# A change to a kernel

A Trainium2 kernel in raw Bass. Each change is traced through the code before it is run; then its result is given, and at the end why.

## The inputs

From the reference program:

~~~python
kernel_name = 'mk_cond_seq_d2_seqx_r2_0f648b'
~~~

The reference program's inputs, by name, type and shape:

~~~text
x: float32 [8, 512, 512]
fside_BxS_0: float32 [8, 512]
cond_1024: float32 [8, 512]
L0_cond_Wq: float32 [512, 512]
L0_cond_bq: float32 [512]
L0_cond_Wk: float32 [512, 512]
L0_cond_bk: float32 [512]
L0_cond_Wv: float32 [512, 512]
L0_cond_bv: float32 [512]
L0_cond_W1: float32 [512, 2048]
L0_cond_b1: float32 [2048]
L0_cond_W2: float32 [2048, 512]
L0_cond_b2: float32 [512]
L0_cond_Wc: float32 [1024, 3072]
L0_cond_bc: float32 [3072]
L0_cond_ln1_g: float32 [512]
L0_cond_ln1_b: float32 [512]
L0_cond_ln2_g: float32 [512]
L0_cond_ln2_b: float32 [512]
L1_cond_norm1_g: float32 [512]
L1_cond_norm1_b: float32 [512]
L1_cond_Wq: float32 [512, 512]
L1_cond_Wk: float32 [512, 512]
L1_cond_Wv: float32 [512, 512]
L1_cond_Wo: float32 [512, 512]
L1_cond_norm2_g: float32 [512]
L1_cond_norm2_b: float32 [512]
L1_cond_W1: float32 [512, 2048]
L1_cond_W2: float32 [2048, 512]
L1_cond_ada_W: float32 [512, 3072]
L1_cond_ada_b: float32 [3072]
~~~

## The kernel

This version passes the check below. Parts that the changes do not touch are left out, as marked.

~~~python
from contextlib import ExitStack
import concourse.bass as bass
import numpy as np
from concourse import mybir
F32 = mybir.dt.float32
F32R = mybir.dt.float32r
ACT = mybir.ActivationFunctionType
ALU = mybir.AluOpType
AX = mybir.AxisListType
B, S, D = 8, 512, 512
P = 128
KC = D // P
TT = S // P
FF = 4 * D
FC = FF // P
H = 16
HD = D // H
HG = P // HD
EPS = 1e-5
SCALE0 = float(D) ** -0.5
SCALE1 = float(HD) ** -0.5
PA, PB, PC, PD = range(4)
TURN_TRANSPOSES = [KC, KC, KC + 3 * H, KC]
W_UNITS = [6, FC, 8, FC]
W_FIRST = [0, 6, 6 + FC, 14 + FC]
def seq(phase, n):
    return n + B * phase
def transposes_before(phase, n):
    return KC + sum([KC * B, KC * B, (KC + 3 * H) * B][:phase]) + TURN_TRANSPOSES[phase] * n
QKV_BANK = [4, 5, 6, 7] + 2 * [4, 5, 2, 3]
N_CONST = 21
LN_STEPS = 14
MOD_STEPS = 16
T_ORDER = [(0, 0), (0, 1), (0, 2), (1, 0), (1, 1)]
for _h in range(H):
    T_ORDER += [x for x in ((_h + 2, 0), (_h + 2, 1), (_h + 1, 2)) if x[0] < H]
T_USE = {x: i for i, x in enumerate(T_ORDER)}
def build(nc, a):
    ctx = ExitStack()
    with ctx:
        def sb(name, shape, dt=F32):
            return ctx.enter_context(nc.sbuf_tensor(name, shape, dt))
        def sem(name):
            return ctx.enter_context(nc.semaphore(name))
        R = sb("pe_operands", [P, 40960], F32R)
        W_SLOT = 2048
        def r(at, *shape):
            ap = R[:, at:at + int(np.prod(shape))]
            return ap if len(shape) == 1 else ap.rearrange("p (a b) -> p a b", b=shape[-1])
        XH, XL = r(32768, KC, S), r(34816, KC, S)
        A_W = [[r(W_SLOT * (2 * w + part), KC, D) for part in range(2)] for w in range(3)]
        A_QH, A_QL, A_KH, A_KL, A_VH, A_VL, A_PH, A_PL = [r(12288 + 2048 * i, 4, 512) for i in range(8)]
        SLOT_OF = {PB: [(j + 14) % FC for j in range(FC)], PD: list(range(FC))}
        def w_chunk(phase, j):
            base = W_SLOT * SLOT_OF[phase][j]
            return (r(base, KC, P), r(base + 1024, KC, P)), (r(base + 512, D), r(base + 1536, D))
        HH = [r(36864 + 1024 * i, 512) for i in range(4)]
        HL = [r(36864 + 1024 * i + 512, 512) for i in range(4)]
        C_W = [[r(W_SLOT * (2 * w + part), KC, D) for part in range(2)] for w in range(4)]
        VS = r(16384, TT, H * 96)
        VSH = VS.rearrange("p t (h c) -> p t h c", c=96)
        QS = [r(22528 + 384 * i, TT, 96) for i in range(2)]
        KS = [r(23296 + 384 * i, TT, 96) for i in range(2)]
        QT = [r(24064 + 1024 * i, S) for i in range(3)]
        KT = [r(24576 + 1024 * i, S) for i in range(3)]
        PTH = [r(at, TT, S) for at in (27136, 36864)]
        PTL = [r(at, TT, S) for at in (29184, 38912)]
        OTH = [XH[:, k] for k in range(KC - 1)] + [r(31232, S)]
        OTL = [XL[:, k] for k in range(KC - 1)] + [r(31744, S)]
        MM = sb("minus_max_r", [P, 3, TT], F32R)
        ID_R = sb("identity_r", [P, P], F32R)
        F = sb("work", [P, 12288])
        def f(at, *shape):
            ap = F[:, at:at + int(np.prod(shape))]
            return ap if len(shape) == 1 else ap.rearrange("p (a b) -> p a b", b=shape[-1])
        XLN, Y, XRES = f(0, TT, D), f(2048, KC, S), f(4096, TT, D)
        TMP = [f(6144, 512), f(6656, 512)]
        GATE = f(7168, 512)
        A_P = f(7680, TT, S)
        A_VT = [f(9728, 512), f(10240, 512)]
        BV = f(10752, 512)
        HID = [f(7680 + 512 * i, 512) for i in range(4)]
        B2 = f(9728, 512)
        KF, QF = XLN, Y
        PE = [f(7680 + 512 * i, 512) for i in range(TT)]
        OA = [f(9728, 512), f(10240, 512)]
        ROT = [f(10752, 512), f(11264, 512)]
        SLD = [F[64 * (i % 2):64 * (i % 2) + 64, 10752 + 512 * (i // 2):11264 + 512 * (i // 2)] for i in range(4)]
        RC = f(11776, 512)
        STAGE = sb("weight_stage", [P, 2, 1024])
        STAGE_W = [F[:, 4096 * i:4096 * (i + 1)] for i in range(2)]
        GROW, GBIAS = F[0:B, 8192:10240], F[0:B, 10240:12288]
        COND_ROWS = F[0:B, 0:1024]
        VEC_ROWS = F[0:104, 1024:1152]
        ID_F = sb("identity", [P, P])
        MINUS_HALF = sb("minus_half", [P, TT])
        COS, SIN = sb("cos", [P, TT, HD]), sb("sin", [P, TT, HD])
        CT = sb("cond_T", [P, 8, B])
        ST_ = sb("silu_T", [P, 4, B])
        SE = sb("silu_exp", [P, 4, B])
        VEC = sb("vectors_T", [P, 104])
        MOD = sb("mod_T", [P, 4, 4, B])
        LN_SCALE = sb("ln_scale", [P, 4, KC, B])
        LN_SHIFT = sb("ln_shift", [P, 4, KC, B])
        STATS = sb("bn_stats", [P, TT, 6])
        MV = sb("mean_var", [P, TT, 2])
        VEPS, RSTD = sb("var_eps", [P, TT]), sb("rstd", [P, TT])
        MX, NB, SM, RS = sb("row_max", [P, 4]), sb("minus_scaled_max", [P, 4]), sb("row_sum", [P, 4]), sb("row_sum_inv", [P, 4])
        DEN = sb("denominators", [P, 2, HG, S // P])
        DENI = sb("denominators_inv", [P, 2, HG, S // P])
        MX1 = sb("row_max_heads", [P, 3, TT])
        PS = ctx.enter_context(nc.psum_tensor("psum", [P, 8, 512], F32))
        VECQ, VECK, VECB1 = 80, 84, 88
        x_mid = [nc.dram_tensor(f"x_after_{c}", (B, S, D), F32, kind="Internal").ap() for c in "abc"]
        gates_d = nc.dram_tensor("gates", (4, B, D), F32, kind="Internal").ap()
        den_rows, inv_rows = (nc.dram_tensor(x, (2, HG, S), F32, kind="Internal").ap() for x in ("denominator_rows", "inverse_rows"))
        x_in = [a["x"], *x_mid]
        x_out = [*x_mid, a["out"]]
        def tokens(ap, n):
            return ap[bass.ds(n, 1)].rearrange("o (t p) d -> p (o t) d", p=P)
# ... lines 121 to 149 left out
        def since(eng, semaphore, value):
            if not isinstance(value, int) or value > 0:
                eng.wait_ge(semaphore, value)
        def operand_free(eng, phase, n, k):
            if phase == PC and k < KC - 1:
                since(eng, c_wok, (KC - 1) * n + k + 1)
            else:
                s, per = [(a_qkv, 12), (m_up[PB], FC), (c_qkv, 12), (m_up[PD], FC)][phase]
                since(eng, s, per * n + per)
        def transposes_c(n, h, what):
            return transposes_before(PC, n) + (T_USE[h, what] + 1 if h >= 0 else 0)
        def after(phase, n, last):
            if not last:
                return phase, n + 1
            return (phase + 1, 0) if phase < PD else None
        def over_sequences(eng, body, phase):
            body(phase, 0, True, False)
            with eng.Fori(1, B - 1) as n:
                body(phase, n, False, False)
            body(phase, B - 1, False, True)
        block = ctx.enter_context(nc.Block())
        @block.sync
        def _(sp):
# ... lines 173 to 211 left out
            def load_ln(phase, n):
                if phase > PA:
                    since(sp, stored, 16 * (seq(phase - 1, n) + 1))
                first = isinstance(n, int) and n == 0
                if phase == PC and not first:
                    sp.wait_ge(c_stack, 4 * H * n)
                elif phase == PD and first:
                    sp.wait_ge(c_stack, 4 * H * B)
                elif first:
# ... lines 221 to 224 left out
            def load_residual(phase, n):
                turn = seq(phase, n)
                since(sp, stored, 16 * turn)
                sp.dma_start(XRES, tokens(x_in[phase], n)).then_inc(res_ld, 16)
                sp.dma_start(GATE, gates_d[phase, bass.ds(n, 1), :].rearrange("o d -> (o d)").partition_broadcast(P)).then_inc(gate_ld, 16)
# ... lines 230 to 233 left out
            sp.wait_ge(gates_st, 16)
            load_residual(PA, 0)
            sp.dma_start(BV, a["bv"].partition_broadcast(P)).then_inc(row_ld, 16)
            def denominators(n, h):
                g, q = h // HG, h % HG
                sp.wait_ge(c_ocp, H * n + h + 1)
                sp.dma_start(den_rows[g % 2, q:q + 1, :], SLD[h % 4][32:33, :]).then_inc(c_den[q], 16)
                if q == HG - 1:
                    since(sp, c_deni, KC * n + g - 1)
                    for s_ in c_den:
                        sp.wait_ge(s_, 16 * (KC * n + g + 1))
                    sp.dma_start(DEN[:, g % 2], den_rows[g % 2].rearrange("q (p i) -> p q i", i=S // P)).then_inc(c_dencp, 16)
                    sp.wait_ge(c_deni, KC * n + g + 1)
                    sp.dma_start(inv_rows[g % 2].rearrange("q (p i) -> p q i", i=S // P), DENI[:, g % 2]).then_inc(c_denst, 16)
                    sp.wait_ge(c_denst, 16 * (KC * n + g + 1))
                    since(sp, c_on, KC * n + g)
                    for r_ in range(HG):
                        sp.dma_start(RC[HD * r_:HD * r_ + HD], inv_rows[g % 2, r_].partition_broadcast(HD)).then_inc(c_rcld, 16)
            def body(phase, n, first, last):
                if first and phase in (PB, PD):
                    for j in range(2, 6):
                        load_unit(W_FIRST[phase] + j)
                nxt = after(phase, n, last)
                if phase == PC:
                    for h in range(11):
                        denominators(n, h)
                if nxt:
                    load_ln(*nxt)
                if phase == PC:
                    for h in range(11, H):
                        denominators(n, h)
                if first and phase in (PB, PD):
                    for j in range(6, FC):
                        load_unit(W_FIRST[phase] + j)
                if last and phase < PD:
                    for j in range(8 if phase == PB else 2):
                        load_unit(W_FIRST[phase + 1] + j)
                sp.wait_ge(res_done, TT * (seq(phase, n) + 1))
                sp.dma_start(tokens(x_out[phase], n), XRES).then_inc(stored, 16)
                if nxt:
                    load_residual(*nxt)
                if last and phase == PA:
                    sp.dma_start(B2, a["b2"].partition_broadcast(P)).then_inc(row_ld, 16)
            for phase in range(4):
                over_sequences(sp, body, phase)
            sp.wait_ge(stored, 16 * 4 * B)
        @block.gpsimd
        def _(pool):
            pool.memset(ID_F[:], 0.0).then_inc(consts, 1)
            pool.memset(MINUS_HALF[:], -0.5).then_inc(consts, 1)
            pool.wait_ge(consts, 2)
            pool.affine_select(out=ID_F[:], in_=ID_F[:], compare_op=ALU.not_equal, fill=1.0, base=0,
                               pattern=[[-1, P]], channel_multiplier=1).then_inc(consts, 1)
            def rstd(turn):
                pool.wait_ge(ln_v, LN_STEPS * turn + 10)
                pool.tensor_tensor(RSTD[:], VEPS[:], MINUS_HALF[:], ALU.pow).then_inc(ln_rstd, 1)
            def add_residual(phase, n):
                turn = seq(phase, n)
                pool.wait_ge(res_ld, 16 * (turn + 1))
                for t in range(TT):
                    if phase == PB:
                        pool.wait_ge(gate_ld, 16 * (turn + 1))
                        pool.wait_ge(b_gelu, TT * n + t + 1)
                        pool.tensor_tensor(TMP[t % 2], TMP[t % 2], GATE, ALU.mult).then_inc(res_step, 1)
                        pool.wait_ge(res_step, TT * n + t + 1)
                    else:
                        pool.wait_ge(tmp_rdy, TT * (turn) + t + 1)
                    pool.tensor_tensor(XRES[:, t], XRES[:, t], TMP[t % 2], ALU.add).then_inc(res_done, 1)
            rstd(0)
            def plain_body(phase, n, first, last):
                nxt = after(phase, n, last)
                if nxt:
                    rstd(seq(*nxt))
                add_residual(phase, n)
            def c_body(phase, n, first, last):
                def rope(n, us):
                    for u in us:
                        dst = (QF, KF)[u // TT][:, u % TT]
                        pool.wait_ge(c_evac, 12 * n + u + 1)
                        pool.tensor_tensor(dst, dst, ROT[u % 2], ALU.add).then_inc(c_rope, 1)
                if first:
                    rope(n, range(TT))
                rope(n, range(TT, 2 * TT))
                for h in range(H):
                    for t in range(TT):
                        if t % 2 == 0:
                            pool.wait_ge(c_exp, 64 * n + TT * h + t + 1)
                        else:
                            pool.wait_ge(c_phd, 32 * n + 2 * h + t // 2 + 1)
                        pool.tensor_tensor(PTL[h % 2][:, t], PE[t], PTH[h % 2][:, t].bitcast(F32), ALU.subtract).then_inc(c_pl, 1)
                    if h == 14:
                        nxt = after(phase, n, last)
                        if nxt:
                            rstd(seq(*nxt))
                if not last:
                    rope(n + 1, range(TT))
                add_residual(phase, n)
            for phase in range(4):
                over_sequences(pool, c_body if phase == PC else plain_body, phase)
        @block.vector
        def _(dve):
            dve.wait_ge(consts, 3)
            dve.tensor_copy(ID_R[:], ID_F[:]).then_inc(idr_rdy, 1)
            dve.wait_ge(vec_done, 1)
            dve.tensor_copy(CT[:], PS[:, 0, 0:64].rearrange("p (k b) -> p k b", b=B)).then_inc(const_evac, 1)
            dve.tensor_copy(VEC[:], PS[:, 0, 64:168]).then_inc(const_evac, 1)
            dve.wait_ge(const_evac, 2)
            dve.wait_ge(silu_a, 1)
            dve.tensor_scalar(SE[:], SE[:], 1.0, None, ALU.add).then_inc(silu_a, 1)
            dve.wait_ge(silu_a, 2)
            dve.reciprocal(SE[:], SE[:]).then_inc(silu_a, 1)
            dve.wait_ge(silu_a, 3)
            dve.tensor_tensor(ST_[:], CT[:, 4:8], SE[:], ALU.mult).then_inc(const_evac, 1)
            def split_unit(u, dst_hi, dst_lo, w_count):
                slot = u % 2
                dve.wait_ge(w_ld[slot], w_count)
                dve.tensor_copy(dst_hi, STAGE[:, slot, :]).then_inc(w_split, 1)
                dve.wait_ge(w_split, 2 * u + 1)
                dve.tensor_tensor(dst_lo, STAGE[:, slot, :], dst_hi.bitcast(F32), ALU.subtract).then_inc(w_split, 1)
            arrived = []
            count = [0, 0]
            for u in range(sum(W_UNITS)):
                phase = max(p for p in range(4) if W_FIRST[p] <= u)
                count[u % 2] += 16 if phase in (PA, PC) else 32
                arrived.append(count[u % 2])
            def split_square(phase, j):
                u = W_FIRST[phase] + j
                base = W_SLOT * 2 * (j // 2) + 1024 * (j % 2)
                split_unit(u, R[:, base:base + 1024], R[:, base + W_SLOT:base + W_SLOT + 1024], arrived[u])
            def split_chunk(phase, j):
                u = W_FIRST[phase] + j
                base = W_SLOT * SLOT_OF[phase][j]
                split_unit(u, R[:, base:base + 1024], R[:, base + 1024:base + 2048], arrived[u])
            for j in range(2):
                split_square(PA, j)
            steps = 0
            for layer in range(2):
                dve.wait_ge(modw_done, 6 * layer + 6)
                for half in range(2):
                    v0 = ((1, 4), (0, 3))[layer][half]
                    bias = VEC[:, 24 * layer + 4 * v0:24 * layer + 4 * v0 + 8]
                    dst = MOD[:, 2 * half:2 * half + 2].rearrange("p v f b -> p (v f) b")
                    src = PS[:, 1 + layer, 64 * half:64 * half + 64].rearrange("p (v b) -> p v b", b=B)
                    since(dve, mod_steps, steps)
                    dve.tensor_tensor(dst, src, bias.unsqueeze(2).broadcast_to([P, 8, B]), ALU.add).then_inc(mod_steps, 1)
                    steps += 1
                dve.wait_ge(mod_steps, steps)
                for half in range(2):
                    ln = 2 * layer + half
                    m_g, m_b = ((MOD[:, 2 * half], MOD[:, 2 * half + 1]), (MOD[:, 2 * half + 1], MOD[:, 2 * half]))[layer]
                    gain = VEC[:, 48 + 8 * ln:52 + 8 * ln].unsqueeze(2).broadcast_to([P, KC, B])
                    offset = VEC[:, 52 + 8 * ln:56 + 8 * ln].unsqueeze(2).broadcast_to([P, KC, B])
                    dve.scalar_tensor_tensor(LN_SCALE[:, ln], m_g, 1.0, gain, ALU.add, ALU.mult).then_inc(mod_steps, 1)
                    dve.scalar_tensor_tensor(LN_SHIFT[:, ln], m_g, 1.0, offset, ALU.add, ALU.mult).then_inc(mod_steps, 1)
                    steps += 2
                    dve.wait_ge(mod_steps, steps)
                    dve.tensor_tensor(LN_SHIFT[:, ln], LN_SHIFT[:, ln], m_b, ALU.add).then_inc(mod_steps, 1)
                    steps += 1
                for half in range(2):
                    g = 2 * layer + half
                    dve.tensor_tensor(GROW[:, g * D:(g + 1) * D], PS[0:B, 3 + g, :], GBIAS[:, g * D:(g + 1) * D],
                                      ALU.add).then_inc(gate_evac, 1)
            assert steps == MOD_STEPS
            for j in range(2, 6):
                split_square(PA, j)
            def ln_stats(turn):
                dve.wait_ge(xln_ld, 16 * (turn + 1))
                since(dve, ln_v, LN_STEPS * turn)
                for t in range(TT):
                    dve.bn_stats(STATS[:, t], XLN[:, t]).then_inc(ln_v, 1)
                dve.wait_ge(ln_v, LN_STEPS * turn + 4)
                dve.memset(VEPS[:], EPS).then_inc(ln_v, 1)
                for t in range(TT):
                    dve.bn_aggr(MV[:, t], STATS[:, t]).then_inc(ln_v, 1)
                dve.wait_ge(ln_v, LN_STEPS * turn + 9)
                dve.tensor_tensor(VEPS[:], MV[:, :, 1], VEPS[:], ALU.add).then_inc(ln_v, 1)
            def ln_norm(turn):
                dve.wait_ge(ln_rstd, turn + 1)
                for t in range(TT):
                    dve.tensor_scalar(XLN[:, t], XLN[:, t], MV[:, t, 0:1], RSTD[:, t:t + 1], ALU.subtract, ALU.mult).then_inc(ln_v, 1)
            def split_x(turn):
                for k in range(KC):
                    dve.wait_ge(xh_rdy, KC * turn + k + 1)
                    dve.tensor_tensor(XL[:, k], Y[:, k], XH[:, k].bitcast(F32), ALU.subtract).then_inc(xl_rdy, 1)
            def tmp_free(turn, t):
                since(dve, res_done, TT * turn + t - 1)
            ln_stats(0)
            ln_norm(0)
            split_x(0)
            def a_body(phase, n, first, last):
                turn = seq(phase, n)
                nxt = after(phase, n, last)
                for u in range(2 * KC):
# ... lines 427 to 429 left out
                    dve.scalar_tensor_tensor(lo[:, k], PS[:, u % 4, :], VEC[:, vec + k:vec + k + 1], hi[:, k].bitcast(F32),
                                             ALU.add, ALU.subtract).then_inc(a_evac, 1)
                    if u == 2 and nxt:
                        ln_stats(seq(*nxt))
                    if u == 4 and nxt:
                        ln_norm(seq(*nxt))
                if first:
                    dve.wait_ge(row_ld, 16)
# ... lines 438 to 461 left out
                if nxt:
                    split_x(seq(*nxt))
                dve.wait_ge(gate_ld, 16 * (turn + 1))
                dve.wait_ge(a_rs, n + 1)
# ... lines 466 to 469 left out
            def mlp_body(phase, n, first, last):
                turn = seq(phase, n)
                nxt = after(phase, n, last)
                for j in range(FC):
                    if first and j + 2 < FC:
                        if j == 0:
                            dve.wait_ge(*((a_pv, TT * B) if phase == PB else (c_wo, TT * B)))
                        split_chunk(phase, j + 2)
                    dve.wait_ge(m_hi[phase], FC * n + j + 1)
                    dve.tensor_tensor(HL[j % 4], HID[j % 4], HH[j % 4].bitcast(F32), ALU.subtract).then_inc(m_lo[phase], 1)
                    if j == 7 and nxt:
                        ln_stats(seq(*nxt))
                    if j == 8 and nxt:
                        ln_norm(seq(*nxt))
                    if last and phase == PB and j >= 12:
                        if j == 12:
                            dve.wait_ge(m_down[PB], FC * n + 10)
                        for i in range(2):
                            split_square(PC, 2 * (j - 12) + i)
                if nxt:
                    split_x(seq(*nxt))
                if first and phase == PB:
                    dve.wait_ge(row_ld, 32)
                if phase == PD:
# ... lines 494 to 501 left out
            def c_body(phase, n, first, last):
                turn = seq(phase, n)
                nxt = after(phase, n, last)
                if first:
# ... lines 506 to 511 left out
                def rope(n, us):
                    for u in us:
                        t = u % TT
                        dst = (QF, KF)[u // TT][:, t].rearrange("p (h d) -> p h d", d=HD)
                        src = PS[:, QKV_BANK[u], :].rearrange("p (h d) -> p h d", d=HD)
                        rot = ROT[u % 2].rearrange("p (h d) -> p h d", d=HD)
                        dve.wait_ge(c_qkv, 12 * n + u + 1)
                        since(dve, c_rope, 8 * n + u - 1)
                        if u == 0:
                            since(dve, c_oadd, H * n)
                        dve.tensor_tensor(dst, src, COS[:, t].unsqueeze(1).broadcast_to([P, H, HD]), ALU.mult).then_inc(c_rot, 1)
                        dve.tensor_tensor(rot[:, :, 0:HD // 2], src[:, :, 1::2],
                                          SIN[:, t, 0:HD // 2].unsqueeze(1).broadcast_to([P, H, HD // 2]), ALU.mult).then_inc(c_rot, 1)
                        dve.wait_ge(c_rot, 16 * n + 2 * u + 2)
                        dve.tensor_tensor(rot[:, :, HD // 2:HD], src[:, :, 0::2],
                                          SIN[:, t, HD // 2:HD].unsqueeze(1).broadcast_to([P, H, HD // 2]), ALU.mult).then_inc(c_evac, 1)
                if first:
                    rope(n, range(TT))
                rope(n, range(TT, 2 * TT))
                def stack(h):
                    i = h % 2
                    dve.wait_ge(t_done, transposes_c(n, h - 2, 1))
                    cols = slice(h * HD, (h + 1) * HD)
                    halves = ((QF, QS[i], slice(0, 2), slice(64, 96)), (KF, KS[i], slice(0, 3, 2), slice(32, 64)))
                    for src, st, hi2, _ in halves:
                        out = st.rearrange("p t (c d) -> p t c d", d=HD)[:, :, hi2, :]
                        dve.tensor_copy(out, src[:, :, cols].unsqueeze(2).broadcast_to([P, TT, 2, HD])).then_inc(c_stack, 1)
                    for x, (src, st, _, lo) in enumerate(halves):
                        dve.wait_ge(c_stack, 4 * (H * n + h) + x + 1)
                        dve.tensor_tensor(st[:, :, lo], src[:, :, cols], st[:, :, 0:HD].bitcast(F32), ALU.subtract).then_inc(c_stack, 1)
                def maximum(h, s):
                    if s == 0:
                        since(dve, c_mm, H * n + max(h - 2, 0))
                    e = TT * h + s
                    dve.wait_ge(c_s, 64 * n + e + 1)
                    dve.reduce_max(MX1[:, h % 3, s:s + 1], PS[:, e % 2, :], AX.X).then_inc(c_max, 1)
                def minus_max(h):
                    dve.wait_ge(c_max, 64 * n + TT * h + TT)
                    dve.wait_ge(t_done, transposes_c(n, h - 3, 2))
                    dve.tensor_scalar(MM[:, h % 3], MX1[:, h % 3], -1.0, None, ALU.mult).then_inc(c_mm, 1)
                def sum_head(h):
                    g, q = h // HG, h % HG
                    if q == 0:
                        since(dve, c_ol, KC * n + g - 1)
                    dve.wait_ge(c_ocp, H * n + h + 1)
                    dve.tensor_tensor(OA[g % 2][HD * q:HD * (q + 1)], PS[64:96, 5, :], SLD[h % 4][0:HD], ALU.add).then_inc(c_oadd, 1)
                def invert(g):
                    dve.wait_ge(c_dencp, 16 * (KC * n + g + 1))
                    since(dve, c_denst, 16 * (KC * n + g - 1))
                    dve.reciprocal(DENI[:, g % 2], DEN[:, g % 2]).then_inc(c_deni, 1)
                def normalise(g):
                    dve.wait_ge(c_rcld, 64 * (KC * n + g + 1))
                    dve.wait_ge(c_oadd, H * n + HG * (g + 1))
                    dve.tensor_tensor(OA[g % 2], OA[g % 2], RC, ALU.mult).then_inc(c_on, 1)
                def low(g):
                    dve.wait_ge(c_oh, KC * n + g + 1)
                    dve.tensor_tensor(OTL[g], OA[g % 2], OTH[g].bitcast(F32), ALU.subtract).then_inc(c_ol, 1)
                def v_low(t):
                    dve.wait_ge(c_vhi, TT * n + t + 1)
                    dve.tensor_tensor(VSH[:, t, :, 0:HD], PS[:, QKV_BANK[8 + t], :].rearrange("p (h d) -> p h d", d=HD),
                                      VSH[:, t, :, 64:96].bitcast(F32), ALU.subtract).then_inc(c_evac, 1)
                def prob_hi(h, t):
                    dve.wait_ge(c_exp, 64 * n + TT * h + t + 1)
                    if t == 1:
                        since(dve, c_o, H * n + h - 1)
                    dve.tensor_copy(PTH[h % 2][:, t], PE[t]).then_inc(c_phd, 1)
                dve.wait_ge(c_rope, 8 * n + 8)
                stack(0)
                v_low(0)
                stack(1)
                v_low(1)
                maximum(0, 0)
                maximum(0, 1)
                v_low(2)
                maximum(0, 2)
                maximum(0, 3)
                minus_max(0)
                v_low(3)
                stack(2)
                for s in range(TT):
                    maximum(1, s)
                minus_max(1)
                for h in range(H + 1):
                    if h + 3 < H:
                        stack(h + 3)
                    if h < H:
                        prob_hi(h, 1)
                    if h in (8, 12, 16):
                        low((h - 8) // HG)
                    if h + 2 < H:
                        maximum(h + 2, 0)
                        maximum(h + 2, 1)
                    if h in (7, 11, 15):
                        normalise((h - 7) // HG)
                    if h < H:
                        prob_hi(h, 3)
                    if h >= 1:
                        sum_head(h - 1)
                    if h + 2 < H:
                        maximum(h + 2, 2)
                        maximum(h + 2, 3)
                        minus_max(h + 2)
                    if h in (5, 9, 13):
                        invert((h - 5) // HG)
                    if h == 14 and nxt:
                        ln_stats(seq(*nxt))
                    if h == 15 and nxt:
                        ln_norm(seq(*nxt))
                invert(KC - 1)
                if last:
                    for j in range(2):
                        split_chunk(PD, j)
                if nxt:
                    split_x(seq(*nxt))
                if not last:
                    rope(n + 1, range(2))
                normalise(KC - 1)
                low(KC - 1)
                if not last:
                    rope(n + 1, range(2, TT))
                dve.wait_ge(gate_ld, 16 * (turn + 1))
                for t in range(TT):
                    dve.wait_ge(c_wo, TT * n + t + 1)
                    tmp_free(turn, t)
                    dve.tensor_tensor(TMP[t % 2], PS[:, t, :], GATE, ALU.mult).then_inc(tmp_rdy, 1)
            for phase in range(4):
                over_sequences(dve, (a_body, mlp_body, c_body, mlp_body)[phase], phase)
        @block.scalar
        def _(act):
            act.wait_ge(const_evac, 1)
            act.activation(SE[:], CT[:, 4:8], ACT.Exp, scale=-1.0).then_inc(silu_a, 1)
            def evacuate_y(phase, n):
                turn = seq(phase, n)
                since(act, xl_rdy, KC * turn)
                for k in range(KC):
                    act.wait_ge(t_done, transposes_before(phase, n) - KC + k + 1)
                    act.activation(Y[:, k], PS[:, 6 + k % 2, :], ACT.Identity,
                                   scale=LN_SCALE[:, phase, k, bass.ds(n, 1)], bias=LN_SHIFT[:, phase, k, bass.ds(n, 1)]).then_inc(y_rdy, 1)
            def split_x(phase, n, prev):
                turn = seq(phase, n)
                for k in range(KC):
                    if prev:
                        operand_free(act, *prev, k)
                    act.wait_ge(y_rdy, KC * turn + k + 1)
                    act.activation(XH[:, k], Y[:, k], ACT.Identity).then_inc(xh_rdy, 1)
            act.wait_ge(mod_steps, MOD_STEPS)
            evacuate_y(PA, 0)
            split_x(PA, 0, None)
            def a_body(phase, n, first, last):
                nxt = after(phase, n, last)
                since(act, a_s, TT * n)
                for u in range(2 * KC):
                    hi, vec = ((A_QH, VECQ), (A_KH, VECK))[u // KC]
                    k = u % KC
                    act.wait_ge(a_qkv, 12 * n + u + 1)
                    act.activation(hi[:, k], PS[:, u % 4, :], ACT.Identity, bias=VEC[:, vec + k:vec + k + 1]).then_inc(a_qkh, 1)
                since(act, a_pv, TT * n)
                for t in range(TT):
                    act.wait_ge(a_evac, 12 * n + 8 + t + 1)
                    act.activation(A_VH[:, t], A_VT[t % 2], ACT.Identity).then_inc(a_vhi, 1)
                if nxt:
                    evacuate_y(*nxt)
                since(act, a_rs, n)
                for s in range(TT):
                    act.wait_ge(a_mx, 8 * n + 2 * s + 2)
                    act.activation(A_P[:, s], PS[:, s, :], ACT.Exp, bias=NB[:, s:s + 1], scale=SCALE0,
                                   accum_out=SM[:, s:s + 1]).then_inc(a_exp, 1)
                for s in range(TT):
                    act.wait_ge(a_pp, TT * n + s + 1)
                    act.activation(A_PH[:, s], PS[:, 4 + s % 2, :], ACT.Identity).then_inc(a_ppa, 1)
                if nxt:
                    split_x(*nxt, (phase, n))
            def mlp_body(phase, n, first, last):
                nxt = after(phase, n, last)
                for j in range(FC):
                    act.wait_ge(m_up[phase], FC * n + j + 1)
                    since(act, m_lo[phase], FC * n + j - 3)
                    if first and phase == PD and j == 0:
                        act.wait_ge(c_pl, 64 * B)
                    bias = VEC[:, VECB1 + j:VECB1 + j + 1] if phase == PB else 0.0
                    act.activation(HID[j % 4], PS[:, 4 + j % 2, :], ACT.Gelu, bias=bias).then_inc(m_gelu[phase], 1)
                    act.wait_ge(m_gelu[phase], FC * n + j + 1)
                    since(act, m_down[phase], FC * n + j - 3)
                    act.activation(HH[j % 4], HID[j % 4], ACT.Identity).then_inc(m_hi[phase], 1)
                    if j == 10 and nxt:
                        evacuate_y(*nxt)
                if nxt:
                    split_x(*nxt, (phase, n))
                if phase == PB:
                    for t in range(TT):
                        act.wait_ge(tmp_rdy, TT * seq(phase, n) + t + 1)
                        act.activation(TMP[t % 2], TMP[t % 2], ACT.Gelu).then_inc(b_gelu, 1)
            def c_body(phase, n, first, last):
                nxt = after(phase, n, last)
                if first:
                    act.wait_ge(m_down[PB], FC * B)
                since(act, c_o, H * n)
                def v_hi(t):
                    act.wait_ge(c_qkv, 12 * n + 8 + t + 1)
                    act.activation(VSH[:, t, :, 64:96], PS[:, QKV_BANK[8 + t], :].rearrange("p (h d) -> p h d", d=HD), ACT.Identity).then_inc(c_vhi, 1)
                def evacuate(h, what, rows, dst):
                    act.wait_ge(t_done, transposes_c(n, h, what))
                    act.activation(dst, PS[0:rows, 6 + T_USE[h, what] % 2, :], ACT.Identity).then_inc(t_evac, 1)
                def evacuate_q(h):
                    since(act, c_st, 64 * n + TT * max(h - 2, 0))
                    evacuate(h, 0, 96, QT[h % 3][0:96])
                def evacuate_k(h):
                    evacuate(h, 1, 96, KT[h % 3][0:96])
                def evacuate_m(h):
                    evacuate(h, 2, 1, QT[h % 3][96:97])
                def copy_out(h):
                    act.wait_ge(c_o, H * n + h + 1)
                    since(act, c_oadd, H * n + h - 3)
                    since(act, c_den[h % HG], 16 * (KC * n + h // HG))
                    if h == 0:
                        act.wait_ge(c_rope, 8 * n + 8)
                    act.activation(SLD[h % 4], PS[0:64, 5, :], ACT.Identity).then_inc(c_ocp, 1)
                def normalised_hi(g):
                    act.wait_ge(c_on, KC * n + g + 1)
                    act.activation(OTH[g], OA[g % 2], ACT.Identity).then_inc(c_oh, 1)
                def exponential(h, t):
                    e = TT * h + t
                    act.wait_ge(c_st, 64 * n + e + 1)
                    since(act, c_pl, 64 * n + e - 3)
                    if h == 0 and t == 0 and first:
                        act.wait_ge(m_lo[PB], FC * B)
                    if t == 0:
                        since(act, c_o, H * n + h - 1)
                    if t % 2 == 0:
                        act.activation(PTH[h % 2][:, t], PS[:, 2 + e % 3, :], ACT.Exp, scale=SCALE1).then_inc(c_pha, 1)
                    act.activation(PE[t], PS[:, 2 + e % 3, :], ACT.Exp, scale=SCALE1).then_inc(c_exp, 1)
# ... lines 743 to 751 left out
                for h in range(H + 1):
# ... lines 753 to 758 left out
                    if h < H:
                        exponential(h, 1)
                        exponential(h, 2)
                        exponential(h, 3)
                    if h == H and nxt:
                        evacuate_y(*nxt)
                    if h >= 1:
# ... lines 766 to 770 left out
                if nxt:
                    split_x(*nxt, (phase, n))
                normalised_hi(KC - 1)
            for phase in range(4):
                over_sequences(act, (a_body, mlp_body, c_body, mlp_body)[phase], phase)
        @block.tensor
        def _(pe):
            def product(out, x, w, start, stop):
                (xh, xl), (wh, wl) = x, w
                pe.matmul(out, xh, wh, start=start, stop=False)
                pe.matmul(out, xh, wl, start=False, stop=False)
                return pe.matmul(out, xl, wh, start=False, stop=stop)
# ... lines 783 to 808 left out
            def transpose_x(phase, n):
                turn = seq(phase, n)
                pe.wait_ge(ln_v, LN_STEPS * (turn + 1))
                for k in range(KC):
                    since(pe, y_rdy, KC * turn + k - 1)
                    for t in range(TT):
                        mm = pe.transpose(PS[:, 6 + k % 2, P * t:P * t + P], XLN[:, t, P * k:P * k + P], ID_F[:])
                    mm.then_inc(t_done, 1)
            pe.wait_ge(gate_evac, 4)
            transpose_x(PA, 0)
            def a_body(phase, n, first, last):
                turn = seq(phase, n)
                nxt = after(phase, n, last)
                if first:
# ... lines 823 to 843 left out
                for s in range(TT):
# ... lines 845 to 848 left out
                    mm.then_inc(a_s, 1)
                    if s == 1 and nxt:
                        transpose_x(*nxt)
                def transpose_p(s):
                    pe.wait_ge(a_exp, TT * n + s + 1)
                    since(pe, a_ppe, TT * n + s - 1)
                    for t in range(TT):
                        mm = pe.transpose(PS[:, 4 + s % 2, P * t:P * t + P], A_P[:, s, P * t:P * t + P], ID_F[:])
                    mm.then_inc(a_pp, 1)
                def attend(s):
                    pe.wait_ge(a_ppe, TT * n + s + 1)
                    if s == 0:
                        pe.wait_ge(a_vlo, TT * n + TT)
                    for t in range(TT):
                        cols = slice(P * t, P * t + P)
                        mm = product(PS[:, s, :], (A_PH[:, s, cols], A_PL[:, s, cols]), (A_VH[:, t], A_VL[:, t]), t == 0, t == TT - 1)
                    mm.then_inc(a_pv, 1)
                transpose_p(0)
                transpose_p(1)
                for s in range(TT):
                    attend(s)
                    if s + 2 < TT:
                        transpose_p(s + 2)
            def mlp_body(phase, n, first, last):
                turn = seq(phase, n)
                nxt = after(phase, n, last)
                def up(j):
                    if first:
                        pe.wait_ge(w_split, 2 * (W_FIRST[phase] + j + 1))
                        if j < 2:
                            pe.wait_ge(*((a_ppe, TT * B) if phase == PB else (c_oadd, H * B)))
                    since(pe, m_gelu[phase], FC * n + j - 1)
                    (wh, wl), _ = w_chunk(phase, j)
                    for k in range(KC):
                        if j == 0:
                            pe.wait_ge(xl_rdy, KC * turn + k + 1)
                        mm = product(PS[:, 4 + j % 2, :], (wh[:, k], wl[:, k]), (XH[:, k], XL[:, k]), k == 0, k == KC - 1)
                    mm.then_inc(m_up[phase], 1)
                def down(j):
                    pe.wait_ge(m_lo[phase], FC * n + j + 1)
                    _, w = w_chunk(phase, j)
                    for t in range(TT):
                        if j == 0:
                            pe.wait_ge(tmp_rdy, TT * (turn - 1) + t + 1)
                        cols = slice(P * t, P * t + P)
                        mm = product(PS[:, t, :], (HH[j % 4][:, cols], HL[j % 4][:, cols]), w, j == 0, j == FC - 1)
                    mm.then_inc(m_down[phase], 1)
                up(0)
                for j in range(FC):
                    if j + 1 < FC:
                        up(j + 1)
                    down(j)
                    if j == 9 and nxt:
                        transpose_x(*nxt)
            def c_body(phase, n, first, last):
                turn = seq(phase, n)
                nxt = after(phase, n, last)
                if first:
                    pe.wait_ge(w_split, 2 * W_FIRST[PD])
                def project(n, u):
                    t, turn = u % TT, seq(PC, n)
                    if u >= 4:
                        pe.wait_ge(c_evac, 12 * n + u - 3)
# ... lines 912 to 929 left out
                def transpose_bank(h, what):
                    use = T_USE[h, what]
                    if use < 2:
                        since(pe, y_rdy, KC * (turn + 1))
                    else:
                        pe.wait_ge(t_evac, 48 * n + use - 1)
                    return PS[:, 6 + use % 2, :].bitcast(F32R)
                def transpose_qk(h, what):
                    bank = transpose_bank(h, what)
                    pe.wait_ge(c_stack, 4 * (H * n + h) + what + 3)
                    st = (QS, KS)[what][h % 2]
                    for t in range(TT):
                        mm = pe.transpose(bank[0:96, P * t:P * t + P], st[:, t], ID_R[:])
                    mm.then_inc(t_done, 1)
                def transpose_m(h):
                    bank = transpose_bank(h, 2)
                    pe.wait_ge(c_mm, H * n + h + 1)
                    for t in range(TT):
                        mm = pe.transpose(bank[0:1, P * t:P * t + P], MM[:, h % 3, t:t + 1], ID_R[:])
                    mm.then_inc(t_done, 1)
                def scores(h, s):
                    e = TT * h + s
                    if s == 0:
                        pe.wait_ge(t_evac, 48 * n + T_USE[h, 1] + 1)
                    if e < 2:
                        pe.wait_ge(tmp_rdy, TT * turn)
                    else:
                        pe.wait_ge(c_max, 64 * n + e - 1)
                    pe.matmul(PS[:, e % 2, :], QT[h % 3][0:96, P * s:P * s + P], KT[h % 3][0:96], start=True, stop=True).then_inc(c_s, 1)
                def scores_t(h, t):
                    e = TT * h + t
                    if t == 0:
                        pe.wait_ge(t_evac, 48 * n + T_USE[h, 2] + 1)
                    if e == 0:
                        pe.wait_ge(c_evac, 12 * n + 12)
                    since(pe, c_exp, 64 * n + max(e - 2, 0))
                    pe.matmul(PS[:, 2 + e % 3, :], KT[h % 3][0:97, P * t:P * t + P], QT[h % 3][0:97], start=True, stop=True).then_inc(c_st, 1)
                def attend(h, t):
                    if t == 0:
                        since(pe, c_oadd, H * n + h)
                    pe.wait_ge(c_pl, 64 * n + TT * h + t + 1)
                    v = VS[:, t, 96 * h:96 * h + 96]
                    pe.matmul(PS[0:96, 5, :], v, PTH[h % 2][:, t], start=t == 0, stop=False)
                    mm = pe.matmul(PS[0:96, 5, :], v, PTL[h % 2][:, t], start=False, stop=t == TT - 1)
                    if t == TT - 1:
                        mm.then_inc(c_o, 1)
                if first:
                    for u in range(TT):
                        project(n, u)
                for u in range(TT, 10):
                    project(n, u)
                if first:
                    pe.wait_ge(c_ones, 7)
                transpose_qk(0, 0)
                transpose_qk(0, 1)
                project(n, 10)
                scores(0, 0)
                scores(0, 1)
                project(n, 11)
                scores(0, 2)
                scores(0, 3)
                transpose_m(0)
                transpose_qk(1, 0)
                transpose_qk(1, 1)
                for s in range(TT):
                    scores(1, s)
                def out_product(k, tiles):
                    wh, wl = C_W[3]
                    for t in tiles:
                        if t == 0:
                            pe.wait_ge(c_ol, KC * n + k + 1)
                            pe.wait_ge(c_max, 64 * n + 64)
                        if k == 0 and t == 2:
                            pe.wait_ge(c_exp, 64 * n + 64)
                        cols = slice(P * t, P * t + P)
                        mm = product(PS[:, t, :], (OTH[k][:, cols], OTL[k][:, cols]), (wh[:, k], wl[:, k]), k == 0, k == KC - 1)
                        if k == KC - 1:
                            mm.then_inc(c_wo, 1)
                        elif t == TT - 1:
                            mm.then_inc(c_wok, 1)
                for h in range(H):
                    ahead = h + 2 < H
                    if ahead:
                        transpose_qk(h + 2, 0)
                    scores_t(h, 0)
                    if ahead:
                        transpose_qk(h + 2, 1)
                    scores_t(h, 1)
                    scores_t(h, 2)
                    if h >= 1:
                        attend(h - 1, 0)
                        attend(h - 1, 1)
                    if ahead:
                        scores(h + 2, 0)
                        scores(h + 2, 1)
                    scores_t(h, 3)
                    if h >= 1:
                        attend(h - 1, 2)
                        attend(h - 1, 3)
                    if h + 1 < H:
                        transpose_m(h + 1)
                    if ahead:
                        scores(h + 2, 2)
                        scores(h + 2, 3)
                if nxt:
                    pe.wait_ge(t_evac, 48 * n + 48)
                    transpose_x(*nxt)
                out_product(0, range(2))
                attend(H - 1, 0)
                out_product(0, range(2, TT))
                attend(H - 1, 1)
                out_product(1, range(TT))
                attend(H - 1, 2)
                attend(H - 1, 3)
                out_product(2, range(TT))
                if not last:
                    for u in range(TT):
                        project(n + 1, u)
                out_product(3, range(TT))
            for phase in range(4):
                over_sequences(pe, (a_body, mlp_body, c_body, mlp_body)[phase], phase)
_INS = {
    "x": "x", "fside": "fside_BxS_0", "cond": "cond_1024",
    "Wq0": "L0_cond_Wq", "bq": "L0_cond_bq", "Wk0": "L0_cond_Wk", "bk": "L0_cond_bk", "Wv0": "L0_cond_Wv", "bv": "L0_cond_bv",
    "W1_0": "L0_cond_W1", "b1": "L0_cond_b1", "W2_0": "L0_cond_W2", "b2": "L0_cond_b2", "Wc": "L0_cond_Wc", "bc": "L0_cond_bc",
    "ln1_g": "L0_cond_ln1_g", "ln1_b": "L0_cond_ln1_b", "ln2_g": "L0_cond_ln2_g", "ln2_b": "L0_cond_ln2_b",
    "n1_g": "L1_cond_norm1_g", "n1_b": "L1_cond_norm1_b", "n2_g": "L1_cond_norm2_g", "n2_b": "L1_cond_norm2_b",
    "Wq1": "L1_cond_Wq", "Wk1": "L1_cond_Wk", "Wv1": "L1_cond_Wv", "Wo1": "L1_cond_Wo",
    "W1_1": "L1_cond_W1", "W2_1": "L1_cond_W2", "ada_W": "L1_cond_ada_W", "ada_b": "L1_cond_ada_b",
}
def rope_tables():
    inv = (1.0 / 10000.0 ** (np.arange(0, HD, 2, dtype=np.float32) / np.float32(HD))).astype(np.float32)
    freqs = np.outer(np.arange(S, dtype=np.float32), inv).astype(np.float32)
    emb = np.concatenate([freqs, freqs], -1)
    sign = np.where(np.arange(HD) < HD // 2, -1.0, 1.0).astype(np.float32)
    return np.cos(emb).astype(np.float32), (np.sin(emb).astype(np.float32) * sign).astype(np.float32)
def kernel(**inputs):
    import concourse.bacc as bacc
    from concourse.bass_utils import run_bass_kernel_spmd
    nc = bacc.Bacc("TRN2", target_bir_lowering=False, num_devices=1, dynamic_dma_scratch_size=1024)
    arrays = {f"in_{k}": np.ascontiguousarray(inputs[name]) for k, name in _INS.items()}
    arrays["in_cos"], arrays["in_sin"] = rope_tables()
    a = {n[3:]: nc.dram_tensor(n, v.shape, F32, kind="ExternalInput").ap() for n, v in arrays.items()}
    a["out"] = nc.dram_tensor("out_x", (B, S, D), F32, kind="ExternalOutput").ap()
    build(nc, a)
    r = run_bass_kernel_spmd(nc, [arrays], core_ids=[0])
    return r.results[0]["out_x"]
~~~

## The check

Each version is built for the chip and then run in the instruction-level simulator with its race detector on. The run must end, and the outputs must be finite and agree with the reference within bounds. A version can fail by a data race, a semaphore race, a deadlock, NaN or inf, wrong values, a read of memory that it has not written, or a refusal by the build. The simulator fills memory that was never written with NaN and refuses most reads of bytes that still belong to an earlier tile.

## Change 1, to the kernel above

~~~diff
--- before.py
+++ after.py
@@ -321,7 +321,7 @@
                         else:
                             pool.wait_ge(c_phd, 32 * n + 2 * h + t // 2 + 1)
                         pool.tensor_tensor(PTL[h % 2][:, t], PE[t], PTH[h % 2][:, t].bitcast(F32), ALU.subtract).then_inc(c_pl, 1)
-                    if h == 14:
+                    if h == H - 3:
                         nxt = after(phase, n, last)
                         if nxt:
                             rstd(seq(*nxt))
@@ -613,16 +613,16 @@
                         minus_max(h + 2)
                     if h in (5, 9, 13):
                         invert((h - 5) // HG)
-                    if h == 14 and nxt:
+                    if h == H - 3 and nxt:
                         ln_stats(seq(*nxt))
-                    if h == 15 and nxt:
+                    if h == H - 2 and nxt:
                         ln_norm(seq(*nxt))
-                invert(KC - 1)
                 if last:
                     for j in range(2):
                         split_chunk(PD, j)
                 if nxt:
                     split_x(seq(*nxt))
+                invert(KC - 1)
                 if not last:
                     rope(n + 1, range(2))
                 normalise(KC - 1)
@@ -1031,15 +1031,15 @@
                     if ahead:
                         scores(h + 2, 2)
                         scores(h + 2, 3)
+                out_product(0, range(TT))
+                attend(H - 1, 0)
                 if nxt:
                     pe.wait_ge(t_evac, 48 * n + 48)
                     transpose_x(*nxt)
-                out_product(0, range(2))
-                attend(H - 1, 0)
-                out_product(0, range(2, TT))
                 attend(H - 1, 1)
-                out_product(1, range(TT))
+                out_product(1, range(2))
                 attend(H - 1, 2)
+                out_product(1, range(2, TT))
                 attend(H - 1, 3)
                 out_product(2, range(TT))
                 if not last:
~~~

### Trace

1. The hunks, in order.
 - Pool `c_body`: `rstd(nxt)` moves from after head 14 to after head 13 (`ln_v`, `ln_rstd`, RSTD).
 - Vector `c_body`: `ln_stats` moves from h=14 to h=13 and `ln_norm` from h=15 to h=14 (XLN, STATS, MV, VEPS, `ln_v`).
 - Vector tail: `invert(KC - 1)` (DEN, DENI, `c_dencp`, `c_deni`) moves behind `split_chunk(PD, j)` and `split_x(nxt)`.
 - Tensor tail: all of `out_product(0)` and `attend(15,0)` now precede `transpose_x`; `out_product(1)` is split around `attend(15,2)` (banks 0-3, 5, 6/7).

2. Is XLN loaded in time for `ln_stats` at h=13? XLN shares bytes with KF. For a next phase-C sequence, `load_ln` waits `c_stack >= 4 * H * n` with n the next index, so every stack of the current sequence must be done. `stack(15)` is issued at h=12 (`h + 3 < H`). SP reaches `load_ln` after `denominators(0..10)`, whose last group need is `invert(1)` at h=9 and `c_ocp` 11. All of that lies before h=13, so the load can land. Parts of `load_ln` are left out.

3. Do Pool and Vector block each other there? Pool's `rstd` waits `ln_v` 14*turn+10, incremented at the end of Vector's h=13. Before that, Pool's head 13 needs `prob_hi(13,1)` and `prob_hi(13,3)`, both earlier in the same trip. `ln_norm` at h=14 waits `ln_rstd`, which Pool signals before head 14. The earlier version had the same pairing, one head later; the counts are unchanged, and this runs forward.

4. Tensor tail: can `out_product(0, range(TT))` stall ahead of `attend(15,0)`? It needs `c_ol` 4n+1 (`low(0)`, h=8), `c_max` 64n+64 (`maximum(15,3)`, h=13) and `c_exp` 64n+64 (`exponential(15,3)`). That exponential needs `c_pl` 64n+60 and, at t=0, `c_o` 16n+14; neither depends on head 15's attend. `attend(15,0)` needs `c_oadd` 16n+15, from `sum_head(14)` at Vector h=15, which needs `attend(14,3)`, already issued in the Tensor loop. No cycle is visible here.

5. Accumulation: splitting `out_product(1)` keeps k order within each bank 0-3, with `start` only at k=0. `attend` uses bank 5, and the transposes use 6 and 7 behind `t_evac` 48n+48. On trn2 the Trainium skill's PSUM page says that a first matmul clears has_written bits only in its own bank, so interleaving different banks destroys no partial sum. `c_wok` still fires at t=3 for k=0,1,2.

6. Vector tail for n=0..6: does `split_x` before `invert(3)` wait on `invert(3)`? `split_x` waits `xh_rdy`; Scalar's `split_x` waits `y_rdy` and `operand_free`, meaning `c_wok` up to 3n+3, or `c_qkv` 12n+12 for k=3. `c_wok` 3n+3 needs `out_product(2)`, hence `low(2)` at h=16, inside the loop. Scalar's `normalised_hi(3)` comes after its own `split_x`. None of these needs `c_deni` 4n+4, so these trips proceed.

7. Last trip, n=7, `last` true: Vector now runs `split_chunk(PD, 0)` before `invert(3)`. Its first line is `dve.wait_ge(w_ld[slot], w_count)`, with u = W_FIRST[PD] = 6+16+8 = 30, slot 0. The count: even units of PA give 3*16=48, PB 8*32=256, PC 4*16=64, total 368; unit 30 adds 32, so the wait is for 400.

8. Who loads unit 30? In SP's body, `if last and phase < PD:` calls `load_unit(W_FIRST[phase + 1] + j)` for j=0,1 at phase PC. PD's own first body starts at j=2, and PB's last body loads the eight PC units. The body of `load_unit` is left out, but the call's place on SP is printed: after `for h in range(11, H): denominators(n, h)`.

9. Does SP get past `denominators(7, 15)`? There g=3, q=3. After the DEN load comes `sp.wait_ge(c_deni, KC * n + g + 1)`, that is 28+4=32. The only increment of `c_deni` is in `invert`. Seven full sequences give 28 and `invert(0..2)` of n=7 gives 31. The 32nd is `invert(3)`, now behind Vector's wait for `w_ld[0]` >= 400.

10. So SP waits for Vector's `invert(3)`, and Vector waits for a load that SP has not issued. Both are single program streams, so neither can skip ahead. The old order put `invert(KC - 1)` first, which released SP.

11. Weighing: the Pool, Tensor and non-last Vector moves showed no fault. The cycle in steps 7-10 is reached on every schedule at the last phase-C sequence, before any output of phase D is stored. The forecast is a deadlock between SP and Vector.

Verdict before the run: it deadlocks (chance of passing: 3 in 100).

### Result

The version deadlocked.

~~~text
DeadlockException: Deadlock detected!
simulate(): machine quiescent with 19 timeline(s) still parked — deadlock:
  core 0 I-14020: parked on SemWait { wait: SyncWait { sync_type: semaphore, id: 174, ant_name: Some("c_attn_lo"), wait_mode: sem_ge_imm, wait_value: Some(32), wait_reg: None }, receive_overhead_ns: 12 }
  core 0 I-1566: parked on SemWait { wait: SyncWait { sync_type: semaphore, id: 125, ant_name: Some("branch_ready"), wait_mode: sem_ge_imm, wait_value: Some(93), wait_reg: None }, receive_overhead_ns: 35 }
  core 0 I-4549: parked on SemWait { wait: SyncWait { sync_type: semaphore, id: 112, ant_name: Some("weights_0"), wait_mode: sem_ge_imm, wait_value: Some(400), wait_reg: None }, receive_overhead_ns: 7 }
[cut]
~~~

## Trying a fix

Step 10 already names the cycle. The message's `weights_0` at 400 is Vector's `w_ld[0]` wait of step 7; `c_attn_lo` at 32 is likely Tensor's `c_ol` wait, and `branch_ready` at 93 likely Pool's `tmp_rdy` wait, 4*23+1. SP's `c_deni` wait is not in the cut message.

~~~diff
--- before.py
+++ after.py
@@ -618,10 +618,10 @@
                     if h == H - 2 and nxt:
                         ln_norm(seq(*nxt))
+                if nxt:
+                    split_x(seq(*nxt))
+                invert(KC - 1)
                 if last:
                     for j in range(2):
                         split_chunk(PD, j)
-                if nxt:
-                    split_x(seq(*nxt))
-                invert(KC - 1)
                 if not last:
                     rope(n + 1, range(2))
~~~

The 32nd `c_deni` now comes before the wait for 400, so SP can finish `denominators(7, 15)` and load units 30 and 31. `split_x` stays ahead of `invert(KC - 1)`; at n=7 it needs `c_wok` up to 24, reachable after `low(2)`. `invert` still precedes `rope`, whose ROT shares bytes with SLD. Counts and space are unchanged. The remaining risk is a race, which the deadlock hid, or a wait in a left-out line. Chance of passing: 90 in 100.

The patched version passed the check.

The run confirms that the cycle is gone and that no race, which the forecast left open, was hidden behind it in the simulator; the patched version was not run on a chip. The patch cures the fault and keeps the whole change except the place of `split_chunk`. That loop now follows `split_x` in the last trip, so those two weight splits no longer come ahead of it. The two semaphore readings marked likely rest on left-out declarations.

## Why change 1 failed

The rule comes from the code. An engine's stream stops at an unmet `wait_ge`, so an increment placed behind a wait cannot help meet it.

A chip would hang too (not run). The waits are real semaphores, and the Trainium skill's page on debugging hangs lists unsatisfiable semaphore waits as a usual cause.

The trace in hindsight. The forecast was right. Steps 7 to 10 decided it, and they hold. Step 8 rests partly on `load_unit`, whose body is left out, but the call that matters is printed; step 2 likewise says that parts of `load_ln` are left out. The patched version settles two doubts for the simulator: step 6, since it keeps `split_x` ahead of `invert(KC - 1)`, and steps 2 to 5, since it keeps the earlier `rstd`, `ln_stats` and `ln_norm` and the new Tensor tail.

To carry over. When a call that increments a semaphore is moved later on its engine, list each wait it now stands behind and check that the engine meeting that wait is not itself waiting, directly or through other engines, for the moved increment. Do this for the last loop trip separately where `last` adds work.
